# A change to a kernel

A Trainium2 kernel in Tile for eight cores. Each change is traced through the code before it is run; then its result is given, and at the end why.

## The inputs

From the reference program:

~~~python
kernel_name = 'mk_seq_postln_d1_jaxref_r4_cd425a'
~~~

The reference program's inputs, by name, type and shape, before any split over the cores:

~~~text
L0_attn_x: bfloat16 [8, 512, 256]
L0_attn_ln_w: bfloat16 [2, 256]
L0_attn_ln_b: bfloat16 [2, 256]
L0_attn_in_proj_w: bfloat16 [2, 1160, 256]
L0_attn_conv_w: bfloat16 [2, 640, 4]
L0_attn_conv_b: bfloat16 [2, 640]
L0_attn_dt_bias: bfloat16 [2, 8]
L0_attn_A_log: bfloat16 [2, 8]
L0_attn_D: bfloat16 [2, 8]
L0_attn_rms_w: bfloat16 [2, 512]
L0_attn_out_proj_w: bfloat16 [2, 256, 512]
L0_ffn_gate_w: bfloat16 [256, 8]
L0_ffn_gate_b: bfloat16 [8]
L0_ffn_w1: bfloat16 [8, 256, 2048]
L0_ffn_b1: bfloat16 [8, 2048]
L0_ffn_w2: bfloat16 [8, 1024, 256]
L0_ffn_b2: bfloat16 [8, 256]
~~~

## The kernel

This version passes the check below.

~~~python
import concourse.bass as bass
from concourse import mybir
F32 = mybir.dt.float32
F16 = mybir.dt.float16
BF16 = mybir.dt.bfloat16
ALU = mybir.AluOpType
ACT = mybir.ActivationFunctionType
EPS = 1e-5
CAP = 192
def input_shard_spec():
    return {"L0_attn_x": (("core_a", "core_b", "hbm"), None, None)}
def kernel(tc, ins, outs):
    nc = tc.nc
    V, S, G, T = nc.vector, nc.scalar, nc.gpsimd, nc.tensor
    out = outs[0]
    P = 128
    x_d = ins["L0_attn_x"]
    from contextlib import ExitStack
    with ExitStack() as es:
        cst = es.enter_context(tc.sbuf_pool(name="cst", bufs=1))
        sm = es.enter_context(tc.sbuf_pool(name="sm", bufs=2))
        aes = ExitStack()
        aw = aes.enter_context(tc.sbuf_pool(name="aw", bufs=1))
        wk2 = aes.enter_context(tc.sbuf_pool(name="wk2", bufs=2))
        wk3 = aes.enter_context(tc.sbuf_pool(name="wk3", bufs=3))
        psM = aes.enter_context(tc.psum_pool(name="psM", bufs=5))
        psS = aes.enter_context(tc.psum_pool(name="psS", bufs=1))
        xb = cst.tile([P, 4, 256], BF16, name="xb")
        nc.sync.dma_start(xb[:], x_d[0].rearrange("(c p) d -> p c d", p=P))
        wn, wdt, won = [], [], []
        for l in range(2):
            wn.append(aw.tile([P, 9, 256], BF16, name=f"wn{l}"))
            wdt.append(aw.tile([8, 256], BF16, name=f"wdt{l}"))
            won.append(aw.tile([P, 2, 512], BF16, name=f"won{l}"))
        rows = aw.tile([26, P], BF16, name="rows")
        cwr = aw.tile([10, 512], BF16, name="cwr")
        dtbr = aw.tile([1, 16], BF16, name="dtbr")
        AD = aw.tile([P, 2, 16], BF16, name="AD")
        def load_w(l):
            w_d = ins["L0_attn_in_proj_w"]
            nc.sync.dma_start(wn[l][:, 4:9, :], w_d[l, 512:1152, :].rearrange("(j p) d -> p j d", p=P))
            nc.sync.dma_start(wdt[l][:], w_d[l, 1152:1160, :])
            nc.sync.dma_start(wn[l][:, 0:4, :], w_d[l, 0:512, :].rearrange("(j p) d -> p j d", p=P))
            nc.sync.dma_start(won[l][:], ins["L0_attn_out_proj_w"][l].rearrange("(j p) d -> p j d", p=P))
        nc.scalar.dma_start(rows[10:14, :], ins["L0_attn_ln_w"][:, :].rearrange("l (j p) -> (l j) p", p=P))
        nc.scalar.dma_start(rows[14:18, :], ins["L0_attn_ln_b"][:, :].rearrange("l (j p) -> (l j) p", p=P))
        nc.scalar.dma_start(rows[0:10, :], ins["L0_attn_conv_b"][:, :].rearrange("l (j p) -> (l j) p", p=P))
        nc.scalar.dma_start(rows[18:26, :], ins["L0_attn_rms_w"][:, :].rearrange("l (j p) -> (l j) p", p=P))
        nc.gpsimd.dma_start(cwr[:], ins["L0_attn_conv_w"][:, :, :].rearrange("l (j p) k -> (l j) (p k)", p=P))
        load_w(0)
        nc.gpsimd.dma_start(dtbr[:], ins["L0_attn_dt_bias"][:, :].rearrange("(o l) h -> o (l h)", o=1))
        nc.gpsimd.dma_start(AD[:, 0, :], ins["L0_attn_A_log"][:, :].flatten().partition_broadcast(P))
        nc.gpsimd.dma_start(AD[:, 1, :], ins["L0_attn_D"][:, :].flatten().partition_broadcast(P))
        load_w(1)
        gwb = cst.tile([P, 2, 8], BF16, name="gwb")
        nc.sync.dma_start(gwb[:], ins["L0_ffn_gate_w"][:, :].rearrange("(k p) e -> p k e", p=P))
        gbb = cst.tile([1, 8], BF16, name="gbb")
        nc.sync.dma_start(gbb[:], ins["L0_ffn_gate_b"][:].rearrange("(o e) -> o e", o=1))
        b1b = cst.tile([P, P], BF16, name="b1b")
        nc.sync.dma_start(b1b[:], ins["L0_ffn_b1"][:, :].rearrange("e (j p) -> (e j) p", p=P))
        b2b = cst.tile([8, 256], BF16, name="b2b")
        nc.sync.dma_start(b2b[:], ins["L0_ffn_b2"][:, :])
        w1s, w2s = [], []
        def load_expert(e, pool):
            w = pool.tile([P, 2, 2048], BF16, name=f"w1_{e}")
            nc.sync.dma_start(w[:], ins["L0_ffn_w1"][e].rearrange("(k p) f -> p k f", p=P))
            w1s.append(w)
            w = pool.tile([P, 8, 256], BF16, name=f"w2_{e}")
            nc.sync.dma_start(w[:], ins["L0_ffn_w2"][e].rearrange("(k p) f -> p k f", p=P))
            w2s.append(w)
        for e in range(6):
            load_expert(e, cst)
        nc.scalar.preload_act_table_set("natural_log_exp_and_others")
        ones = cst.tile([P, P], F16, name="ones")
        V.memset(ones[:], 1.0)
        nhalf = cst.tile([P, 4], F32, name="nhalf")
        V.memset(nhalf[:], -0.5)
        epsT = cst.tile([P, 1], F32, name="epsT")
        V.memset(epsT[:], EPS)
        def sel(nm, op, pat, base, cm, dt=F16):
            t = cst.tile([P, P], dt, name=nm)
            G.affine_select(out=t[:], in_=ones[:], pattern=pat, compare_op=op, fill=0.0, base=base, channel_multiplier=cm)
            return t
        identb = sel("identb", ALU.is_equal, [[-1, P]], 0, 1, BF16)
        ident = sel("ident", ALU.is_equal, [[-1, P]], 0, 1)
        tri_inc = sel("tri_inc", ALU.is_ge, [[1, P]], 0, -1)
        tri_gt = sel("tri_gt", ALU.is_gt, [[-1, P]], 0, 1)
        tri_lt = sel("tri_lt", ALU.is_gt, [[1, P]], 0, -1)
        iotai = cst.tile([P, CAP], mybir.dt.int32, name="iotai")
        G.iota(iotai[:], pattern=[[1, CAP]], base=1, channel_multiplier=0)
        iota = cst.tile([P, CAP], F16, name="iota")
        G.tensor_copy(iota[:], iotai[:])
        gw = cst.tile([P, 2, 8], F16, name="gw")
        G.tensor_copy(gw[:], gwb[:])
        b1 = cst.tile([P, 8, 16], F32, name="b1")
        b2 = cst.tile([8, 256], F16, name="b2")
        G.tensor_copy(b2[:], b2b[:])
        vec = aw.tile([P, 26], F32, name="vec")
        cwf = aw.tile([P, 4, 10], F32, name="cwf")
        Aneg = aw.tile([P, 16], F32, name="Aneg")
        Dp = aw.tile([P, 2, 4], F32, name="Dp")
        BTs = []
        for i in range(2):
            t = aw.tile([P, 256], F16, name=f"BT{i}")
            V.memset(t[64:128, :], 0.0)
            BTs.append(t)
        pres = []
        for l in range(2):
            t = aw.tile([P, 5, 516], F16, name=f"pre{l}")
            V.memset(t[:, :, 0:4], 0.0)
            pres.append(t)
        WT = [aw.tile([P, 2, 1160], F16, name=f"WT{l}") for l in range(2)]
        WoT = [aw.tile([P, 4, 256], F16, name=f"WoT{l}") for l in range(2)]
        dconv = [aw.tile([P, 5, 4, P], F16, name=f"dconv{l}") for l in range(2)]
        dD = [aw.tile([P, 4, P], F16, name=f"dD{l}") for l in range(2)]
        def prep_vec():
            ps = psM.tile([P, 26], BF16, name="mm", tag="mm")
            T.transpose(ps[:], rows[:], identb[0:26, 0:26])
            V.tensor_copy(vec[:], ps[:])
        def prep_cw():
            ps = psM.tile([P, 4, 10], BF16, name="mm", tag="mm")
            for k in range(4):
                T.transpose(ps[:, k, :], cwr[:].rearrange("r (p k) -> r k p", k=4)[:, k, :], identb[0:10, 0:10])
            V.tensor_copy(cwf[:], ps[:])
        def prep_b1():
            ps = psM.tile([P, P], BF16, name="mm", tag="mm")
            T.transpose(ps[:], b1b[:], identb[:])
            V.tensor_copy(b1[:].rearrange("p e j -> p (e j)"), ps[:])
        def prep_AD():
            S.activation(Aneg[:], AD[:, 0, :], ACT.Exp)
            G.tensor_scalar(Aneg[:], Aneg[:], -1.0, None, ALU.mult)
            for l in range(2):
                for hh in range(2):
                    G.tensor_copy(Dp[64 * hh:64 * hh + 64, l, :], AD[64 * hh:64 * hh + 64, 1, :].rearrange("p (l q two) -> p l q two", l=2, two=2)[:, l, :, hh])
        def prep_xbc(l):
            for k in range(2):
                ps = psM.tile([P, 5, P], BF16, name="mm", tag="mm")
                for j in range(5):
                    T.transpose(ps[:, j, :], wn[l][:, 4 + j, k * P:(k + 1) * P], identb[:])
                S.copy(WT[l][:, k, 512:1152], ps[:].rearrange("p a b -> p (a b)"))
            ps = psM.tile([P, 2, 8], BF16, name="mm", tag="mm")
            for k in range(2):
                T.transpose(ps[:, k, :], wdt[l][:, k * P:(k + 1) * P], identb[0:8, 0:8])
            S.copy(WT[l][:, :, 1152:1160], ps[:])
        def prep_z(l):
            for k in range(2):
                ps = psM.tile([P, 4, P], BF16, name="mm", tag="mm")
                for j in range(4):
                    T.transpose(ps[:, j, :], wn[l][:, j, k * P:(k + 1) * P], identb[:])
                S.copy(WT[l][:, k, 0:512], ps[:].rearrange("p a b -> p (a b)"))
        def prep_o(l):
            ps = psM.tile([P, 4, 256], BF16, name="mm", tag="mm")
            for j in range(4):
                for m in range(2):
                    T.transpose(ps[:, j, m * P:(m + 1) * P], won[l][:, m, j * P:(j + 1) * P], identb[:])
            for j in range(4):
                V.tensor_scalar(WoT[l][:, j, :], ps[:, j, :], vec[:, 18 + 4 * l + j:19 + 4 * l + j], None, ALU.mult)
        def prep_dconv(l, eng):
            for j in (4, 0, 1, 2, 3):
                for k in range(4):
                    eng.tensor_scalar(dconv[l][:, j, k, :], ident[:], cwf[:, k, 5 * l + j:5 * l + j + 1], None, ALU.mult)
        def prep_dD(l, eng):
            for j in range(4):
                eng.tensor_scalar(dD[l][:, j, :], ident[:], Dp[:, l, j:j + 1], None, ALU.mult)
        hn = [cst.tile([P, 4, 256], F32, name=f"hn{l}") for l in range(2)]
        hx = cst.tile([P, 4, 256], F32, name="hx")
        hs = [xb, hn[0]]
        res = [xb, hx]
        x1h = cst.tile([P, 4, 256], F16, name="x1h")
        x1T = cst.tile([P, 2, 512], F16, name="x1T")
        Ps0 = cst.tile([P, 4, 2 * CAP], F16, name="Ps0")
        gmv = cst.tile([P, 4, 2], F32, name="gmv")
        grs = cst.tile([P, 4], F32, name="grs")
        lg = cst.tile([P, 4, 8], F32, name="lg")
        m8 = cst.tile([P, 4, 8], F32, name="m8")
        mk = cst.tile([P, 4, 8], F16, name="mk")
        posm = cst.tile([P, 4, 8], F32, name="posm")
        st = {}
        def ln2(src, c0, dst, tag):
            bs = sm.tile([P, 2, 6], F32, name="bs" + tag)
            mv = sm.tile([P, 2, 2], F32, name="mv" + tag)
            rs = sm.tile([P, 2], F32, name="rs" + tag)
            for c in range(2):
                V.bn_stats(bs[:, c, :], src[:, c0 + c, :])
                V.bn_aggr(mv[:, c, :], bs[:, c, :])
            S.activation(rs[:], mv[:, :, 1], ACT.Ln, bias=epsT[:])
            S.activation(rs[:], rs[:], ACT.Exp, scale=-0.5)
            for c in range(2):
                V.tensor_scalar(dst(c), src[:, c0 + c, :], mv[:, c, 0:1], rs[:, c:c + 1], ALU.subtract, ALU.mult)
        def A_steps(l, g):
            D = st[(l, g)] = {}
            c0 = 2 * g
            def a0():
                u = D["u"] = wk2.tile([P, 2, 256], F16, name="u")
                ln2(hs[l], c0, lambda c: u[:, c, :], "a")
            def a1():
                uT = D["uT"] = wk2.tile([P, 2, 256], F16, name="uT")
                ps = psM.tile([P, 2, 2, P], F16, name="mm", tag="mm")
                for k in range(2):
                    for c in range(2):
                        T.transpose(ps[:, k, c, :], D["u"][:, c, k * P:(k + 1) * P], ident[:])
                for k in range(2):
                    V.tensor_scalar(uT[:, k, :], ps[:, k].rearrange("p c t -> p (c t)"), vec[:, 10 + 2 * l + k:11 + 2 * l + k], vec[:, 14 + 2 * l + k:15 + 2 * l + k], ALU.mult, ALU.add)
            def a2():
                ps = psS.tile([P, 2, 8], F32, name="sm", tag="sm")
                for c in range(2):
                    T.matmul(ps[:, c, :], ones[0:1, :], dtbr[:, 8 * l:8 * l + 8], start=(c == 0), stop=False, skip_group_check=True)
                    for k in range(2):
                        T.matmul(ps[:, c, :], D["uT"][:, k, c * P:(c + 1) * P], WT[l][:, k, 1152:1160], start=False, stop=(k == 1), skip_group_check=True)
                ab = sm.tile([P, 2, 8], F32, name="ab")
                S.activation(ab[:], ps[:], ACT.Abs)
                S.activation(ab[:], ab[:], ACT.Exp, scale=-1.0)
                S.activation(ab[:], ab[:], ACT.Ln, bias=1.0)
                dt = D["dt"] = wk2.tile([P, 2, 8], F32, name="dt")
                V.scalar_tensor_tensor(dt[:], ps[:], 0.0, ab[:], ALU.max, ALU.add)
                dA = sm.tile([P, 2, 8], F32, name="dA")
                V.tensor_tensor(dA[:], dt[:], Aneg[:, 8 * l:8 * l + 8].unsqueeze(1).broadcast_to([P, 2, 8]), ALU.mult)
                dAh = D["dAh"] = wk2.tile([P, 2, 8], F16, name="dAh")
                V.tensor_scalar(dAh[:], dA[:], -30000.0, None, ALU.max)
                Wt = D["Wt"] = [wk3.tile([P, 8, P], F16, name="Wt") for _ in range(2)]
                for c in range(2):
                    for eng, o in ((V, slice(0, 4)), (G, slice(4, 8))):
                        eng.tensor_tensor(Wt[c][:, o], tri_inc[:].unsqueeze(1).broadcast_to([P, 4, P]),
                                          dAh[:, c, o].unsqueeze(2).broadcast_to([P, 4, P]), ALU.mult)
            def a3(js):
                def f():
                    ps = psM.tile([P, 2, 256], F32, name="mm", tag="mm")
                    n = len(js)
                    for i, j in enumerate(js):
                        for k in range(2):
                            T.matmul(ps[:, i, :], WT[l][:, k, 512 + j * P:512 + (j + 1) * P], D["uT"][:, k, :], start=(i == 0 and k == 0), stop=(k == 1), skip_group_check=True)
                    (S.copy if js[0] == 0 else V.tensor_copy)(pres[l][:, js[0]:js[0] + n, 4 + 256 * g:260 + 256 * g], ps[:, 0:n, :])
                return f
            def a4():
                ps = psS.tile([P, 2, 8], F32, name="sm", tag="sm")
                T.matmul(ps[:].rearrange("p c h -> p (c h)"), tri_gt[:], D["dAh"][:].rearrange("p c h -> p (c h)"), start=True, stop=True)
                de = D["de"] = wk2.tile([P, 2, 8], F16, name="de")
                S.activation(de[:], ps[:], ACT.Exp)
                D["L"] = [wk3.tile([P, 8, P], F16, name="L") for _ in range(2)]
                D["E"] = wk2.tile([P, 2, 4, P], F16, name="E")
                D["El"] = wk2.tile([P, 2, 4, 1], F32, name="El")
            def a5(c, q):
                def f():
                    ps = psM.tile([P, 4, P], F32, name="mm", tag="mm")
                    T.matmul(ps[:], tri_gt[:], D["Wt"][c][:, 4 * q:4 * q + 4, :], start=True, stop=True)
                    S.activation(D["L"][c][:, 4 * q:4 * q + 4, :], ps[:], ACT.Exp)
                return f
            def a5e(c):
                def f():
                    ps = psM.tile([P, 4, P], F32, name="mm", tag="mm")
                    for hh in range(2):
                        T.matmul(ps[64 * hh:64 * hh + 64], ones[:, 0:64], D["Wt"][c][:].rearrange("p (q two) t -> p q two t", two=2)[:, :, hh, :], start=True, stop=True, skip_group_check=True)
                    S.activation(D["E"][:, c], ps[:], ACT.Exp)
                    S.activation(D["El"][:, c], ps[:, :, P - 1:P], ACT.Exp)
                return f
            def a6(js):
                def f():
                    if js[0] == 4:
                        D["xT"] = wk2.tile([P, 4, 256], F16, name="xT")
                        D["CC"] = wk2.tile([P, 256], F16, name="CC")
                        D["BT"] = BTs[g]
                    ps = psM.tile([P, 2, 256], F32, name="mm", tag="mm")
                    for i, j in enumerate(js):
                        for k in range(4):
                            T.matmul(ps[:, i, :], dconv[l][:, j, k, :], pres[l][:, j, 256 * g + 1 + k:256 * g + 257 + k], start=(i == 0 and k == 0), stop=(k == 3), skip_group_check=True)
                    for i, j in enumerate(js):
                        cb = vec[:, 5 * l + j:5 * l + j + 1]
                        if j < 4:
                            S.activation(D["xT"][:, j, :], ps[:, i, :], ACT.Silu, bias=cb)
                        else:
                            S.activation(D["BT"][0:64, :], ps[0:64, i, :], ACT.Silu, bias=cb[0:64])
                            S.activation(D["CC"][64:128, :], ps[64:128, i, :], ACT.Silu, bias=cb[64:128])
                            V.tensor_copy(D["CC"][0:64, :], D["CC"][64:128, :])
                return f
            def a7(jp):
                def f():
                    if jp == 0:
                        D["zs"] = wk2.tile([P, 4, 256], F16, name="zs")
                    ps = psM.tile([P, 2, 256], F32, name="mm", tag="mm")
                    for i in range(2):
                        j = 2 * jp + i
                        for k in range(2):
                            T.matmul(ps[:, i, :], WT[l][:, k, j * P:(j + 1) * P], D["uT"][:, k, :], start=(i == 0 and k == 0), stop=(k == 1), skip_group_check=True)
                    S.activation(D["zs"][:, 2 * jp:2 * jp + 2, :], ps[:], ACT.Silu)
                return f
            H = dict(ln=a0, uT=a1, dt=a2, p4=a3((4,)), p01=a3((0, 1)), p23=a3((2, 3)), de=a4)
            C = dict(L=[a5(0, 0), a5(0, 1), a5(1, 0), a5(1, 1)], E=[a5e(0), a5e(1)], bc=a6((4,)), x=[a6((0, 1)), a6((2, 3))], z=[a7(0), a7(1)])
            return H, C
        def B_steps(l, g, cc):
            D = st[(l, g)]
            c = 2 * g + cc
            cs = slice(cc * P, cc * P + P)
            R = {}
            def b0():
                px = psS.tile([P, 5, P], F16, name="px", tag="px")
                for j in range(4):
                    T.transpose(px[:, j, :], D["xT"][:, j, cs], ident[:])
                if c < 3:
                    T.transpose(px[:, 4, :], D["BT"][:, cs], ident[:])
                xdt = R["xdt"] = wk2.tile([P, 8, 64], F16, name="xdt")
                V.tensor_tensor(xdt[:], px[:, 0:4, :].rearrange("p a (b q) -> p (a b) q", q=64),
                                D["dt"][:, cc, :].unsqueeze(2).broadcast_to([P, 8, 64]), ALU.mult)
                if c < 3:
                    Bt = R["Bt"] = wk2.tile([P, 64], F16, name="Bt")
                    S.copy(Bt[:], px[:, 4, 0:64])
                    xdd = R["xdd"] = wk2.tile([P, 8, 64], F16, name="xdd")
                    G.tensor_tensor(xdd[:], xdt[:], D["de"][:, cc, :].unsqueeze(2).broadcast_to([P, 8, 64]), ALU.mult)
            def b1():
                pg = psM.tile([P, P], F32, name="mm", tag="mm")
                T.matmul(pg[:], D["BT"][:, cs], D["CC"][:, cs], start=True, stop=True)
                Gm = wk2.tile([P, P], F16, name="Gm")
                V.tensor_tensor(Gm[:], pg[:], tri_inc[:], ALU.mult)
                M = R["M"] = wk2.tile([P, 8, P], F16, name="M")
                V.tensor_tensor(M[:], D["L"][cc][:], Gm[:].unsqueeze(1).broadcast_to([P, 8, P]), ALU.mult)
                if c > 0:
                    Cd = R["Cd"] = wk2.tile([P, 4, P], F16, name="Cd")
                    G.tensor_tensor(Cd[:], D["E"][:, cc], D["CC"][:, cs].unsqueeze(1).broadcast_to([P, 4, P]), ALU.mult)
            def b2():
                py = R["py"] = psS.tile([P, 4, P], F32, name="py", tag="py")
                for q in range(4):
                    T.matmul(py[:, q, :], dD[l][:, q, :], D["xT"][:, q, cs], start=(q == 0), stop=False, skip_group_check=True)
                if c > 0:
                    S0 = st[(l, "S")]
                    for h in range(8):
                        o = slice((h % 2) * 64, (h % 2) * 64 + 64)
                        T.matmul(py[o, h // 2, :], S0[o, h // 2, :], R["Cd"][o, h // 2, :], start=False, stop=False, skip_group_check=True)
            def b3():
                py = R["py"]
                for h in range(8):
                    o = (h % 2) * 64
                    T.matmul(py[o:o + 64, h // 2, :], R["xdt"][:, h, :], R["M"][:, h, :], start=False, stop=True, skip_group_check=True)
                if cc == 0:
                    D["yz"] = wk2.tile([P, 4, 256], F16, name="yz")
                V.tensor_tensor(D["yz"][:, :, cs], py[:], D["zs"][:, :, cs], ALU.mult)
                if c < 3:
                    pS = psM.tile([P, 4, 64], F32, name="mm", tag="mm")
                    for hh in range(2):
                        T.matmul(pS[64 * hh:64 * hh + 64], R["Bt"][:], R["xdd"][:].rearrange("p (q two) x -> p q two x", two=2)[:, :, hh, :], start=True, stop=True, skip_group_check=True)
                    Sn = wk2.tile([P, 4, 64], F16, name="Sn")
                    if c == 0:
                        V.tensor_copy(Sn[:], pS[:])
                    else:
                        tmp = wk2.tile([P, 4, 64], F32, name="tmp")
                        V.tensor_tensor(tmp[:], st[(l, "S")][:], D["El"][:, cc].broadcast_to([P, 4, 64]), ALU.mult)
                        V.tensor_tensor(Sn[:], pS[:], tmp[:], ALU.add)
                    st[(l, "S")] = Sn
            def b4():
                yzc = D["yz"][:, :, cs]
                sq = wk2.tile([P, 4, P], F16, name="sq")
                S.activation(sq[:], yzc, ACT.Square, scale=1.0 / 16.0)
                pq = psS.tile([P, 1], F32, name="sm", tag="sm")
                for j in range(4):
                    T.matmul(pq[:], sq[:, j, :], ones[:, 0:1], start=(j == 0), stop=(j == 3))
                rr = sm.tile([P, 1], F32, name="rr")
                V.tensor_scalar(rr[:], pq[:], 256.0 / 512.0, EPS, ALU.mult, ALU.add)
                G.tensor_tensor(rr[:], rr[:], nhalf[:, 0:1], ALU.pow)
                po = psM.tile([P, 256], F32, name="mm", tag="mm")
                for j in range(4):
                    T.matmul(po[:], D["yz"][:, j, cs], WoT[l][:, j, :], start=(j == 0), stop=(j == 3))
                V.scalar_tensor_tensor(hn[l][:, c, :], po[:], rr[:], res[l][:, c, :], ALU.mult, ALU.add)
                if l == 0:
                    G.tensor_tensor(hx[:, c, :], hn[0][:, c, :], xb[:, c, :], ALU.add)
            return [b0, b1, b2, b3, b4]
        def G_steps(c):
            ya = hn[1][:, c, :]
            def g0():
                bs = sm.tile([P, 6], F32, name="gbs")
                V.bn_stats(bs[:], ya)
                V.bn_aggr(gmv[:, c, :], bs[:])
                S.activation(grs[:, c:c + 1], gmv[:, c, 1:2], ACT.Ln, bias=epsT[:])
                S.activation(grs[:, c:c + 1], grs[:, c:c + 1], ACT.Exp, scale=-0.5)
                V.tensor_scalar(x1h[:, c, :], ya, gmv[:, c, 0:1], grs[:, c:c + 1], ALU.subtract, ALU.mult)
            def g1():
                ps = psM.tile([P, 2, P], F16, name="mm", tag="mm")
                for k in range(2):
                    T.transpose(ps[:, k, :], x1h[:, c, k * P:(k + 1) * P], ident[:])
                V.tensor_copy(x1T[:, :, c * P:(c + 1) * P], ps[:])
                pg = psM.tile([P, 8], F32, name="mm", tag="mm")
                T.matmul(pg[:], ones[0:1, :], gbb[:], start=True, stop=False)
                for k in range(2):
                    T.matmul(pg[:], x1T[:, k, c * P:(c + 1) * P], gw[:, k, :], start=False, stop=(k == 1))
                V.max(m8[:, c, :], pg[:])
                V.tensor_scalar(mk[:, c, :], pg[:], m8[:, c, 1:2], None, ALU.is_ge)
                V.tensor_copy(lg[:, c, :], pg[:])
                pp = psM.tile([P, 8], F32, name="mm", tag="mm")
                for i in range(c):
                    T.matmul(pp[:], ones[:], mk[:, i, :], start=(i == 0), stop=False)
                T.matmul(pp[:], tri_lt[:], mk[:, c, :], start=(c == 0), stop=True)
                V.scalar_tensor_tensor(posm[:, c, :], pp[:], 1.0, mk[:, c, :], ALU.add, ALU.mult)
                for i in range(2):
                    V.tensor_scalar(Ps0[:, c, i * CAP:(i + 1) * CAP], iota[:], posm[:, c, i:i + 1], None, ALU.is_equal)
            return [g0, g1]
        def merge(a, b):
            i = 0
            for n, f in enumerate(a):
                f()
                while i < len(b) and (i + 1) * len(a) <= (n + 1) * len(b):
                    b[i]()
                    i += 1
            for f in b[i:]:
                f()
        def exp_set():
            nc.scalar.preload_act_table_set("natural_log_exp_and_others")
        def silu_set():
            nc.scalar.preload_act_table_set("silu_and_others")
        def run(*fs):
            for f in fs:
                f()
        order = tc.manual_schedule(engines={mybir.EngineType.Activation, mybir.EngineType.Pool})
        with order:
            (H0, C0), (H1, C1) = A_steps(0, 0), A_steps(0, 1)
            H0["ln"]()
            prep_vec()
            prep_cw()
            H1["ln"]()
            H0["uT"]()
            prep_AD()
            prep_xbc(0)
            run(H0["dt"], H0["p4"], H0["p01"], H0["p23"], H0["de"])
            prep_dconv(0, V)
            prep_dD(0, V)
            run(H1["uT"], *C0["L"][:2], H1["dt"])
            run(*C0["L"][2:], H1["de"], *C0["E"], H1["p4"], H1["p01"], H1["p23"])
            prep_z(0)
            run(silu_set, C0["bc"], *C0["x"], *C0["z"], exp_set)
            prep_o(0)
            B0, B1 = B_steps(0, 0, 0), B_steps(0, 0, 1)
            run(*C1["L"][:2], B0[0], *C1["L"][2:], B0[1], B1[0], *C1["E"], silu_set, B0[2], B0[3], B1[1], C1["bc"], B0[4], B1[2], B1[3], *C1["x"], B1[4], *C1["z"], exp_set)
            (H2, C2), (H3, C3) = A_steps(1, 0), A_steps(1, 1)
            B0, B1 = B_steps(0, 1, 0), B_steps(0, 1, 1)
            run(H2["ln"])
            prep_xbc(1)
            run(B0[0], H2["uT"], B0[1], H2["dt"], B1[0], B0[2], H2["p4"], B0[3], H2["p01"], H2["p23"], H2["de"], B1[1], B0[4], B1[2], B1[3], B1[4])
            prep_dconv(1, V)
            prep_dD(1, V)
            run(C2["L"][0], C2["L"][1], H3["ln"], C2["L"][2], C2["L"][3], H3["uT"], H3["dt"], *C2["E"], H3["de"], H3["p4"], H3["p01"], H3["p23"])
            prep_z(1)
            run(silu_set, C2["bc"], *C2["x"], *C2["z"], exp_set)
            prep_o(1)
            prep_b1()
            B0, B1 = B_steps(1, 0, 0), B_steps(1, 0, 1)
            run(*C3["L"][:2], B0[0], *C3["L"][2:], B0[1], B1[0], *C3["E"], silu_set, B0[2], B0[3], B1[1], C3["bc"], B0[4], B1[2], B1[3], *C3["x"], B1[4], *C3["z"])
            B0, B1 = B_steps(1, 1, 0), B_steps(1, 1, 1)
            Gs = [G_steps(c) for c in range(4)]
            run(exp_set, B0[0], B1[0], B0[1], B1[1], B0[2], B0[3], Gs[0][0], B1[2], B0[4], Gs[0][1], B1[3], Gs[1][0], B1[4], Gs[2][0], Gs[1][1], Gs[3][0], silu_set, Gs[2][1], Gs[3][1])
        aes.close()
        wk = es.enter_context(tc.sbuf_pool(name="moe", bufs=1))
        wk2 = es.enter_context(tc.sbuf_pool(name="moe2", bufs=2))
        wk3 = es.enter_context(tc.sbuf_pool(name="moe3", bufs=4))
        psH = es.enter_context(tc.psum_pool(name="psH", bufs=4))
        psG = es.enter_context(tc.psum_pool(name="psG", bufs=2))
        psO = es.enter_context(tc.psum_pool(name="psO", bufs=1))
        for e in (6, 7):
            load_expert(e, wk)
        Ps = [Ps0] + [wk.tile([P, 4, 2 * CAP], F16, name=f"Ps{p}") for p in range(1, 4)]
        Pw = [wk.tile([P, 4, 2 * CAP], F16, name=f"Pw{p}") for p in range(4)]
        x1 = wk.tile([P, 4, 256], F32, name="x1")
        def slots(p):
            for c in range(4):
                for i in range(2):
                    e = 2 * p + i
                    V.tensor_scalar(Ps[p][:, c, i * CAP:(i + 1) * CAP], iota[:], posm[:, c, e:e + 1], None, ALU.is_equal)
        def wslots(p):
            for c in range(4):
                for i in range(2):
                    e = 2 * p + i
                    G.tensor_scalar(Pw[p][:, c, i * CAP:(i + 1) * CAP], iota[:], posm[:, c, e:e + 1], Wg[:, c, e:e + 1], ALU.is_equal, ALU.mult)
        acc = psO.tile([P, 4, 256], F32, name="acc")
        xgs, pts, ats, yws = {}, {}, {}, {}
        def gather(p):
            xg = wk2.tile([P, 2, 2 * CAP], F16, name="xg")
            for k in range(2):
                ps = psG.tile([P, 2 * CAP], F32, name="gt", tag="gt")
                for c in range(4):
                    T.matmul(ps[:], x1h[:, c, k * P:(k + 1) * P], Ps[p][:, c, :], start=(c == 0), stop=(c == 3))
                (V.tensor_copy if k == 0 else S.copy)(xg[:, k, :], ps[:])
            xgs[p] = xg
        def ptrans(p):
            pt = wk2.tile([P, 3, 4, P], F16, name="pt")
            for hf in range(2):
                ps = psG.tile([P, 6, P], F16, name="gt", tag="gt")
                for i in range(6):
                    b, c = divmod(hf * 6 + i, 4)
                    T.transpose(ps[:, i, :], Pw[p][:, c, b * P:(b + 1) * P], ident[:])
                (V.tensor_copy if hf == 0 else S.copy)(pt[:].rearrange("p b c t -> p (b c) t")[:, hf * 6:hf * 6 + 6, :], ps[:])
            pts[p] = pt
        def w1(p, i, fs):
            e = 2 * p + i
            if p not in ats:
                ats[p] = wk2.tile([P, 8, 2 * CAP], BF16, name="at")
            o = slice(i * CAP, (i + 1) * CAP)
            for f in fs:
                ps = psH.tile([P, 2, CAP], F32, name="h", tag="h")
                for g in range(2):
                    col = (1 - g) * 1024 + f * P
                    for k in range(2):
                        T.matmul(ps[:, g, :], w1s[e][:, k, col:col + P], xgs[p][:, k, o], start=(g == 0 and k == 0), stop=(k == 1), skip_group_check=True)
                sg = wk3.tile([P, CAP], BF16, name="sg")
                S.activation(sg[:], ps[:, 0, :], ACT.Silu, bias=b1[:, e, 8 + f:9 + f])
                V.scalar_tensor_tensor(ats[p][:, f, o], ps[:, 1, :], b1[:, e, f:f + 1], sg[:], ALU.add, ALU.mult)
        def w2(p, last=False):
            yw = wk2.tile([P, 3, 256], BF16, name="yw")
            at = ats[p]
            for b in range(3):
                ps = psH.tile([P, 256], F32, name="y", tag="h")
                if b == 1:
                    for i in range(2):
                        for f in range(8):
                            T.matmul(ps[64 * i:64 * i + 64, :], at[:, f, P + 64 * i:P + 64 * i + 64], w2s[2 * p + i][:, f, :],
                                     start=(f == 0), stop=(f == 7), skip_group_check=True)
                else:
                    for f in range(8):
                        T.matmul(ps[:], at[:, f, b * P:(b + 1) * P], w2s[2 * p + b // 2][:, f, :], start=(f == 0), stop=(f == 7))
                (V.tensor_copy if b == 1 else S.copy)(yw[:, b, :], ps[:])
            yws[p] = yw
        def scatter(p, c4=range(4)):
            for b, c in ([(b, c) for b in range(2) for c in range(4)] + [(2, c) for c in range(4)]):
                T.matmul(acc[:, c, :], pts[p][:, b, c, :], yws[p][:, b, :], start=False, stop=(p == 3 and b == 2), skip_group_check=True)
        with tc.manual_schedule(engines={mybir.EngineType.PE, mybir.EngineType.Activation, mybir.EngineType.Pool}):
            gather(0)
            mid = sm.tile([P, 4, 1], F32, name="mid")
            V.tensor_tensor(mid[:], m8[:, :, 0:1], m8[:, :, 1:2], ALU.add)
            ex = sm.tile([P, 4, 8], F32, name="ex")
            V.scalar_tensor_tensor(ex[:], mid[:].broadcast_to([P, 4, 8]), -0.5, lg[:], ALU.mult, ALU.add)
            S.activation(ex[:], ex[:], ACT.Tanh)
            V.tensor_scalar(ex[:], ex[:], 0.5, 0.5, ALU.mult, ALU.add)
            Wg = sm.tile([P, 4, 8], F32, name="Wg")
            V.tensor_tensor(Wg[:], ex[:], mk[:], ALU.mult)
            Wgh = sm.tile([P, 4, 8], F16, name="Wgh")
            V.tensor_copy(Wgh[:], Wg[:])
            pp = psG.tile([P, 8], F32, name="pp", tag="gt")
            for c in range(4):
                T.matmul(pp[:], ones[:], mk[:, c, :], start=(c == 0), stop=(c == 3))
            mxf = sm.tile([P, 1], F32, name="mxf")
            V.tensor_reduce(mxf[:], pp[:], mybir.AxisListType.X, ALU.max)
            mxi = sm.tile([P, 1], mybir.dt.int32, name="mxi")
            V.tensor_copy(mxi[:], mxf[:])
            over = nc.values_load(mxi[0:1, 0:1], min_val=0, max_val=512)
            wslots(0)
            slots(1)
            pwt = psG.tile([8, 4, P], F16, name="pwt", tag="gt")
            w1(0, 0, range(0, 2))
            for c in range(4):
                T.transpose(pwt[:, c, :], Wgh[:, c, :], ident[:])
            WgT = sm.tile([8, 4, P], F16, name="WgT")
            S.copy(WgT[:], pwt[:])
            w1(0, 0, range(2, 4))
            for c in range(4):
                T.matmul(acc[:, c, :], WgT[:, c, :], b2[:], start=(c % 2 == 0), stop=False, skip_group_check=True)
            for p in range(4):
                w1(p, 0, range(4, 8))
                if p == 0:
                    ptrans(0)
                w1(p, 1, range(8))
                if p < 3:
                    gather(p + 1)
                    if p < 2:
                        slots(p + 2)
                    wslots(p + 1)
                    ptrans(p + 1)
                else:
                    for c in range(4):
                        G.tensor_scalar(x1[:, c, :], hn[1][:, c, :], gmv[:, c, 0:1], grs[:, c:c + 1], ALU.subtract, ALU.mult)
                w2(p)
                if p < 3:
                    w1(p + 1, 0, range(0, 4))
                if p == 3:
                    nc.scalar.preload_act_table_set("natural_log_exp_and_others")
                scatter(p)
            with tc.If(over > CAP):
                Wov = wk.tile([P, 4, 8], F32, name="Wov")
                V.tensor_scalar(Wov[:], posm[:], float(CAP), None, ALU.is_gt)
                V.tensor_tensor(Wov[:], Wov[:], Wg[:], ALU.mult)
                for e in range(8):
                    for c in range(4):
                        at = wk.tile([P, 8, P], BF16, name="ato")
                        for f in range(8):
                            ps = psH.tile([P, 2, P], F32, name="h", tag="h")
                            for g in range(2):
                                col = (1 - g) * 1024 + f * P
                                for k in range(2):
                                    T.matmul(ps[:, g, :], w1s[e][:, k, col:col + P], x1T[:, k, c * P:(c + 1) * P], start=(g == 0 and k == 0), stop=(k == 1), skip_group_check=True)
                            sg = wk3.tile([P, P], BF16, name="sg")
                            S.activation(sg[:], ps[:, 0, :], ACT.Silu, bias=b1[:, e, 8 + f:9 + f])
                            V.scalar_tensor_tensor(at[:, f, :], ps[:, 1, :], b1[:, e, f:f + 1], sg[:], ALU.add, ALU.mult)
                        ps = psH.tile([P, 256], F32, name="y", tag="h")
                        for f in range(8):
                            T.matmul(ps[:], at[:, f, :], w2s[e][:, f, :], start=(f == 0), stop=(f == 7))
                        V.scalar_tensor_tensor(x1[:, c, :], ps[:], Wov[:, c, e:e + 1], x1[:, c, :], ALU.mult, ALU.add)
                nc.scalar.preload_act_table_set("natural_log_exp_and_others")
        y2 = wk.tile([P, 4, 256], F32, name="y2")
        obs = [wk.tile([P, 2, 256], BF16, name=f"ob{g}") for g in range(2)]
        every = [wk.tile([P, 8, 512], BF16, name=f"every{g}") for g in range(2)]
        for g in range(2):
            mv = sm.tile([P, 2, 2], F32, name="omv")
            rs = sm.tile([P, 2], F32, name="ors")
            for i in range(2):
                c = 2 * g + i
                V.tensor_tensor(y2[:, c, :], acc[:, c, :], x1[:, c, :], ALU.add)
                bs = sm.tile([P, 6], F32, name="obs")
                V.bn_stats(bs[:], y2[:, c, :])
                V.bn_aggr(mv[:, i, :], bs[:])
            S.activation(rs[:], mv[:, :, 1], ACT.Ln, bias=epsT[:])
            S.activation(rs[:], rs[:], ACT.Exp, scale=-0.5)
            for i in range(2):
                V.tensor_scalar(obs[g][:, i, :], y2[:, 2 * g + i, :], mv[:, i, 0:1], rs[:, i:i + 1], ALU.subtract, ALU.mult)
        with tc.collective(replica_groups=[list(range(8))], shared_outs=[every[0][:], every[1][:]], sems=2) as cc:
            for g in range(2):
                cc.remote_dma_broadcast_einops(every[g][:], obs[g][:].rearrange("p c d -> p (c d)"), remote_sem=cc.sems[g], repeat="R p f -> S p R f")
            for g in range(2):
                cc.wait_inc(cc.sems[g], 16, acquire=[every[g][:]])
        o_d = out[:, :, :].rearrange("r (c p) d -> p r c d", p=P)
        for g in range(2):
            for i in range(2):
                (nc.sync if i == 0 else nc.scalar).dma_start(out=o_d[:, :, 2 * g + i, :], in_=every[g][:, :, i * 256:(i + 1) * 256])
~~~

## The check

Each version is built for the chip and then run in the instruction-level simulator with its race detector on. The run must end, and the outputs must be finite and agree with the reference within bounds. A version can fail by a data race, a semaphore race, a deadlock, NaN or inf, wrong values, a read of memory that it has not written, or a refusal by the build. The simulator fills memory that was never written with NaN and refuses most reads of bytes that still belong to an earlier tile. Tile gives a tile its slot at its first write; tiles of one tag take their slots in the order in which the code first writes them, while other ready work may be reordered; a deadlock over slots is found when the kernel is built. The race detector takes semaphore waits and drains, with what follows from them, as order. Queue order serves between TensorE's matmuls and transposes, except in the row-tile case below; on another engine it does not order a compute instruction's write after an earlier compute instruction's read, whatever the distance. It also counts as data races, when nothing orders them, two engines on one PSUM bank and 32-partition quadrant, reads included; two matmuls from different row tiles of one tiling mode into one bank and quadrant; and two Pool instructions in which different Q7 cores both read or both write the same 16 partitions, the cores being counted from each operand's start partition. A wait on an engine's compute instruction covers its earlier compute instructions. Most reads of SBUF or PSUM bytes last written under another tensor's name are refused, padding included.

## Change 1, to the kernel above

~~~diff
--- before.py
+++ after.py
@@ -1,5 +1,6 @@
 import concourse.bass as bass
 from concourse import mybir
+from concourse import replica_groups as rg
 F32 = mybir.dt.float32
 F16 = mybir.dt.float16
 BF16 = mybir.dt.bfloat16
@@ -535,7 +536,6 @@
             V.tensor_reduce(mxf[:], pp[:], mybir.AxisListType.X, ALU.max)
             mxi = sm.tile([P, 1], mybir.dt.int32, name="mxi")
             V.tensor_copy(mxi[:], mxf[:])
-            over = nc.values_load(mxi[0:1, 0:1], min_val=0, max_val=512)
             wslots(0)
             slots(1)
             pwt = psG.tile([8, 4, P], F16, name="pwt", tag="gt")
@@ -550,14 +550,14 @@
             for p in range(4):
                 w1(p, 0, range(4, 8))
                 if p == 0:
-                    ptrans(0)
+                    over = nc.values_load(mxi[0:1, 0:1], min_val=0, max_val=512)
                 w1(p, 1, range(8))
+                ptrans(p)
                 if p < 3:
                     gather(p + 1)
                     if p < 2:
                         slots(p + 2)
                     wslots(p + 1)
-                    ptrans(p + 1)
                 else:
                     for c in range(4):
                         G.tensor_scalar(x1[:, c, :], hn[1][:, c, :], gmv[:, c, 0:1], grs[:, c:c + 1], ALU.subtract, ALU.mult)
@@ -604,12 +604,18 @@
             S.activation(rs[:], rs[:], ACT.Exp, scale=-0.5)
             for i in range(2):
                 V.tensor_scalar(obs[g][:, i, :], y2[:, 2 * g + i, :], mv[:, i, 0:1], rs[:, i:i + 1], ALU.subtract, ALU.mult)
+        o_d = out[:, :, :].rearrange("r (c p) d -> p r c d", p=P)
         with tc.collective(replica_groups=[list(range(8))], shared_outs=[every[0][:], every[1][:]], sems=2) as cc:
-            for g in range(2):
-                cc.remote_dma_broadcast_einops(every[g][:], obs[g][:].rearrange("p c d -> p (c d)"), remote_sem=cc.sems[g], repeat="R p f -> S p R f")
-            for g in range(2):
-                cc.wait_inc(cc.sems[g], 16, acquire=[every[g][:]])
-        o_d = out[:, :, :].rearrange("r (c p) d -> p r c d", p=P)
-        for g in range(2):
-            for i in range(2):
-                (nc.sync if i == 0 else nc.scalar).dma_start(out=o_d[:, :, 2 * g + i, :], in_=every[g][:, :, i * 256:(i + 1) * 256])
+            for arm in tc.SwitchCoreId([mybir.EngineType.Pool, mybir.EngineType.SP, mybir.EngineType.Activation], n=128):
+                rank = arm.logical % 8
+                base = arm.logical - rank
+                root = rg.PhysicalAddress.from_phys(rg.logical_to_physical_core_id(base))
+                for g in range(2):
+                    cc.remote_dma(every[g][:, rank, :], obs[g][:].rearrange("p c d -> p (c d)"), remote_sem=cc.sems[g],
+                                  pid=root.pnc, routing_id=root.rid, dma_engine_mask=rg.get_dma_mask_from_physical(arm.pa.phys, root.phys))
+                if rank == 0:
+                    total = sum(rg.get_dma_mask_from_physical(rg.logical_to_physical_core_id(base + r), root.phys).bit_count() for r in range(8))
+                    for g in range(2):
+                        cc.wait_inc(cc.sems[g], total, acquire=[every[g][:]])
+                        for i in range(2):
+                            (nc.sync if i == 0 else nc.scalar).dma_start(out=o_d[:, :, 2 * g + i, :], in_=every[g][:, :, i * 256:(i + 1) * 256])
~~~

### Trace

**Step 1, hunks in order.**
- Hunk 1 imports `replica_groups as rg`. It touches no memory.
- Hunk 2 removes `over = nc.values_load(...)` from before `wslots(0)`.
- Hunk 3 puts that load in trip p = 0 between `w1(0, 0, range(4, 8))` and `w1(0, 1, range(8))`. It also moves `ptrans`: every trip now calls `ptrans(p)` after `w1(p, 1, ...)`. This touches tag `gt` (2 banks), `pt` (2 slots) and `Pw[p]`.
- Hunk 4 replaces the eight-way broadcast with a per-core switch. Each core sends `obs[g]` into `every[g][:, rank, :]` of its group's first core. Only rank 0 waits and stores. It touches `cc.sems[0]`, `cc.sems[1]`, `every`, `obs` and `out`.

**Step 2, the register load.** `mxi` is written by `V.tensor_copy(mxi[:], mxf[:])` ahead of both the old and the new place. It has its own tag in `sm`, and nothing else allocates `mxi`, so its slot is not handed on. The only use of `over` is `tc.If(over > CAP)`, after the loop. The name is bound in trip 0, so Python finds it. Could the load hold an engine whose work `mxi` needs? `mxi` needs `mxf`, and `mxf` needs `pp`, whose four matmuls precede the load in PE order. Vector reads `pp` with no dependence on anything after the load. No cycle forms here.

**Step 3, who writes what `ptrans(p)` reads.** It transposes `Pw[p]`, written by `wslots(p)` on Pool.
- p = 0: `wslots(0)` stands before the loop, and `ptrans(0)` comes after `w1(0,1)`.
- p = 1: `wslots(1)` is in trip 0, `ptrans(1)` in trip 1.
- p = 3: `wslots(3)` is in trip 2, `ptrans(3)` in trip 3.

All four are written, under the same names, before the read. `wslots` needs `Wg`, which comes from Vector work ahead of it. The consumer is `scatter(p)`, which reads `pts[p]` at the end of the same trip, after `ptrans(p)`. Each dictionary key exists when used.

**Step 4, slots of tag `gt`.** First writes in PE order are: gather(0) k = 0 and k = 1, `pp`, `pwt`, ptrans(0) hf = 0 and 1, gather(1) two, ptrans(1) two, gather(2) two, ptrans(2) two, gather(3) two, ptrans(3) two. With two slots, and if the tiles are released in this order, each tile waits for the reader of the tile two before it.
- ptrans(0) hf = 0 waits for Vector's reduce of `pp`; hf = 1 waits for `S.copy(WgT[:], pwt[:])`. That copy stands earlier in Activation order than anything in the trip.
- gather(1) k = 0 waits for Vector's copy of hf = 0; k = 1 waits for Activation's copy of hf = 1. In Activation order that copy follows the eight Silu instructions of `w1(0,1)`, whose matmuls PE has already issued.
- In trip 3 there is no gather, and `w2(3)` uses `psH` only.

Does any Activation instruction stand in front of a needed copy while waiting for later PE work? The Silus ahead of it depend on matmuls ahead of the transposes in PE order, so no.

**Step 5, slots of `pt`, `xg`, `at`.** `pt` has two slots. ptrans(2) needs scatter(0) finished, and scatter(0) ends trip 0. Previously two `pt` tiles were alive at once; now ptrans(1) comes after scatter(0), so the pressure falls. `xg` for p + 1 is written while `xg` for p has no remaining use, since `w1(p,1)` is already issued. `at` is unaltered. A PSUM tile of [128, 6, 128] fp16 is 1536 bytes, inside one 2 KiB bank. The transposes have even unit-step runs of 128, so the Trainium skill's page on PSUM puts each element at its own address.

**Step 6, the send.** `every[g]` is [128, 8, 512] BF16, so `every[g][:, rank, :]` is [128, 512]. `obs[g]` flattened is [128, 512] BF16. Ranks 0 to 7 write disjoint rows of 1024 bytes each, and rank 0 sends to itself too. So all eight rows of the root's `every` are filled, and no two senders overlap. `obs[g]` is written by the two `V.tensor_scalar` calls before the collective. `every` stays declared in `shared_outs` for both halves, so the collective still announces the same buffers. How it does so is not printed.

**Step 7, the wait count.** The passing code waits for 16 on each semaphore for eight senders, which is 2 per sender. The new `total` sums `get_dma_mask_from_physical(rank r, root).bit_count()` over r = 0..7, and each sender passes `dma_engine_mask` from the same function with its own `arm.pa.phys` and the same root. If each engine in the mask posts one increment, the sum equals what arrives, whatever the mask widths. The Trainium skill's DMA page describes the counting that way: every participating engine's last descriptor is a +1 write that lands after that engine's data. Whether `remote_dma` adds a top-up as a local copy does is not printed. g = 0 and g = 1 use separate semaphores, so one half's completions cannot fill the other's count. Only the full sum satisfies the wait, so no subset of senders can release it early.

**Step 8, the stores.** In a rank 0 arm, `cc.wait_inc(cc.sems[g], total, acquire=[every[g][:]])` precedes the two `dma_start` calls that read `every[g]`. The acquire names the tile, so Tile has a dependency from the wait to both queues, and SP and Activation are among the switch's engines. Shapes: `o_d[:, :, 2g+i, :]` is [128, 8, 256], the source slice `i*256:(i+1)*256` likewise. The four stores cover c = 0..3 of every r. On the root, `out` is complete, with row r coming from rank r in the same order as before.

**Step 9, the other seven cores.** They send and neither wait nor store, so their own `out` is never written. Is that a failure? The old code had every core write the full `out`. If each core's copy is compared, unwritten NaN would be met on ranks 1 to 7. The printed code has `input_shard_spec` and no output counterpart, so which copies are compared is not shown. This stays open. Their `every` is never written, but no line on those cores reads it either. Nothing waits on their semaphores, so no hang arises there.

**Step 10, building the switch.** There are n = 128 arms, of which ids 0..7 run here. `base` is 0 for all of them, so `root` is core 0 and one rank 0 arm runs. Arms for other chips are built but not entered. Ordinary DMAs inside an arm inside the collective are new, and the builder's rule for them is not printed.

**Step 11, weighing.** The reorder and the moved load close on all slots and names. The gather closes on rows, shapes, separate semaphores and a count built from the same masks as the sends. The riskiest new access is the root's read of `every[g]`, closed by `cc.wait_inc(cc.sems[g], total, acquire=[every[g][:]])`. The remaining risk is the unwritten `out` on seven cores, which would show as NaN if all copies are compared. The forecast is a pass, held with moderate confidence.

Verdict before the run: it passes the check (chance of passing: 57 in 100).

### Result

The version passed the check.

## Why change 1 passed

A near version read memory that it had not written, or went out of bounds:

~~~text
concourse.bass_interp.WorkerFailure: Worker process crashed during simulation: 7 (exit code 1)
Worker 7 raised RuntimeError: Attempt to read data for sbuf tensor every0_4903 (id: 617) accessed memory that's potentially conflicting with
- E_850 (line 241, id: 155)
- El_851 (line 242, id: 156)
- E_1011 (line 241, 
~~~

From that version to this one:

~~~diff
--- before.py
+++ after.py
@@ -605,6 +605,7 @@
             for i in range(2):
                 V.tensor_scalar(obs[g][:, i, :], y2[:, 2 * g + i, :], mv[:, i, 0:1], rs[:, i:i + 1], ALU.subtract, ALU.mult)
+        o_d = out[:, :, :].rearrange("r (c p) d -> p r c d", p=P)
         with tc.collective(replica_groups=[list(range(8))], shared_outs=[every[0][:], every[1][:]], sems=2) as cc:
-            for arm in tc.SwitchCoreId([mybir.EngineType.Pool], n=128):
+            for arm in tc.SwitchCoreId([mybir.EngineType.Pool, mybir.EngineType.SP, mybir.EngineType.Activation], n=128):
                 rank = arm.logical % 8
                 base = arm.logical - rank
@@ -617,6 +618,4 @@
                     for g in range(2):
                         cc.wait_inc(cc.sems[g], total, acquire=[every[g][:]])
-        o_d = out[:, :, :].rearrange("r (c p) d -> p r c d", p=P)
-        for g in range(2):
-            for i in range(2):
-                (nc.sync if i == 0 else nc.scalar).dma_start(out=o_d[:, :, 2 * g + i, :], in_=every[g][:, :, i * 256:(i + 1) * 256])
+                        for i in range(2):
+                            (nc.sync if i == 0 else nc.scalar).dma_start(out=o_d[:, :, 2 * g + i, :], in_=every[g][:, :, i * 256:(i + 1) * 256])
~~~

The change could most easily have broken at the reads of `every[g]`. Every sender now targets only the group's first core, through `pid=root.pnc, routing_id=root.rid`, so on ranks 1 to 7 nothing writes `every`. The stores that read it stand inside `if rank == 0:`, so only the root reads, and there all eight rows `every[g][:, rank, :]` arrive. `cc.wait_inc(cc.sems[g], total, acquire=[every[g][:]])` holds no engine itself. It makes this core's later reads of `every[g]` wait for the count, and a reader inside an arm waits for that arm's `total`.

The near version differs in the lines that matter: its four `dma_start` calls stood after the arms, and only Pool was in the switch. All eight cores therefore stored from `every`. Its message names worker 7 reading `every0_4903`, whose bytes potentially conflict with `E_850` and `El_851`. Those are tiles of the earlier pool that `aes.close()` released, and core 6 had received nothing over them. Moving the stores into the root's arm, with SP and Activation added to the switch, removes that read. The deciding rule is the check's own, shown by the message: most reads of bytes that still belong to an earlier tile are refused, and the reads by these stores were.

The trace in hindsight. One reason in step 9 is false: it says that nothing waits on the other cores' semaphores. Every announced count is waited for at the end of the kernel, on those cores too; no hang arises because the join after the arms pads their counts up to the root's `total`. Step 9 still decided it: on the other seven cores "no line on those cores reads it either", which is exactly what the near version violated, and steps 6 and 8 close the root's side. The result settles the doubts left open: step 9's unwritten `out` on ranks 1 to 7 is accepted by this check, step 7's possible top-up leaves the run passing with `total`, and step 10's ordinary DMAs inside an arm are built. Steps 7, 9 and 10 rested partly on unprinted behaviour of `remote_dma`, of the comparison and of the switch; what a chip would do is not run.

To carry over. When a broadcast to all cores becomes a gather to one, check that every later read of the receive buffer is confined to the core that receives, and that its wait is announced in that same arm.
